# First raw-Bass version of the gated cross-attention and MoE block: Toeplitz convolution, top-2 routing with gather and scatter, and split-precision expert matmuls, all with hand-placed semaphores

A Trainium2 kernel in raw Bass, reviewed for correctness before it was run.

## The reference

~~~python
import numpy as np
import jax
import jax.numpy as jnp
def _softmax(x, axis=-1):
    return jax.nn.softmax(x, axis=axis)
def _gelu(x):
    return jax.nn.gelu(x, approximate=True)
def _silu(x):
    return jax.nn.silu(x)
def _sigmoid(x):
    return jax.nn.sigmoid(x)
def _layernorm(x, axis=-1, eps=1e-05):
    m = jnp.mean(x, axis=axis, keepdims=True)
    v = jnp.var(x, axis=axis, keepdims=True)
    return (x - m) / jnp.sqrt(v + eps)
def _scatter_add(tgt, idx, src, axis=0):
    return tgt.at[idx].add(src)
def _segment_sum(src, seg, n):
    return jax.ops.segment_sum(src, seg, n)
kernel_name = 'mk_flamingo_gated_d1_seqx_r8_4a287d'
def setup_inputs(seed: int=0):
    np.random.seed(seed)
    _w = jnp.asarray
    def _rec_inputs():
        import jax
        import jax.numpy as jnp
        _rk = jax.random.key(seed)
        x = 0.0003765 + 1 * jax.random.normal(jax.random.fold_in(_rk, 1), (8, 128, 256), jnp.float32)
        _lenS = 128 - jax.random.randint(jax.random.fold_in(_rk, 7), (8,), 0, max(1, 128 // 4) + 1, jnp.int32)
        _lenS2 = 128 - jax.random.randint(jax.random.fold_in(_rk, 8), (8,), 0, max(1, 128 // 4) + 1, jnp.int32)
        _ctx_2048P = jax.random.normal(jax.random.fold_in(_rk, 11), (8, 16, 256), jnp.float32)
        _ctx_2048c = jax.random.dirichlet(jax.random.fold_in(_rk, 511), 0.3 * jnp.ones((16,), jnp.float32), (8, 128))
        _ctx_2048t = jnp.einsum('bsk,bkd->bsd', _ctx_2048c, _ctx_2048P)
        _ctx_2048t = _ctx_2048t * jax.lax.rsqrt(jnp.mean(jnp.square(_ctx_2048t)) + 1e-12) * 0.953939
        ctx_2048 = -0.000292821 + 1.00034 * (_ctx_2048t + 0.3 * jax.random.normal(jax.random.fold_in(_rk, 611), (8, 128, 256), jnp.float32))
        _g = jax.random.normal(jax.random.fold_in(_rk, 9001), (2, 1), jnp.float32)
        _g = jnp.sign(_g) * jnp.maximum(jnp.abs(_g), 1.0) + (_g == 0) * 1.0
        g_xattn = _g[0]
        g_ffn = _g[1]
        return (x, ctx_2048, g_xattn, g_ffn)
    x, ctx_2048, g_xattn, g_ffn = _rec_inputs()
    def _L0_xattn_setup():
        import jax, jax.numpy as jnp
        import numpy as np
        key = jax.random.key(seed)
        k1, k2, k3, k4, k5 = jax.random.split(key, 5)
        B, D_MODEL, L = (2, 128, 256)
        HEAD_DIM = 8
        H = D_MODEL // HEAD_DIM
        return {'k': jax.random.normal(k1, (B, D_MODEL, L), dtype=jnp.float32), 'v': jax.random.normal(k2, (B, D_MODEL, L), dtype=jnp.float32), 'q': jax.random.normal(k3, (B, D_MODEL, L), dtype=jnp.float32), 'ssm_kernel': jax.random.normal(k4, (H, L), dtype=jnp.float32), 'D': jax.random.normal(k5, (H,), dtype=jnp.float32), 'head_dim': HEAD_DIM}
    _L0_xattn_all = _L0_xattn_setup()
    _L0_xattn_in = {k: v for k, v in _L0_xattn_all.items() if k in ('ssm_kernel', 'D')}
    del _L0_xattn_all
    def _L0_ffn_setup():
        import math
        import jax, jax.numpy as jnp
        import numpy as np
        NUM_EXPERTS = 8
        TOP_K = 2
        CAP_FACTOR = 1.25
        D_MODEL = 256
        D_HIDDEN = 1024
        B, S = (4, 256)
        key = jax.random.key(seed)
        ks = jax.random.split(key, 6)
        x = jax.random.normal(ks[0], (B, S, D_MODEL), dtype=jnp.float32)
        gating_w = jax.random.normal(ks[1], (D_MODEL, NUM_EXPERTS), dtype=jnp.float32) * (1.0 / math.sqrt(D_MODEL))
        w1 = jax.random.normal(ks[2], (NUM_EXPERTS, D_MODEL, D_HIDDEN), dtype=jnp.float32) * (1.0 / math.sqrt(D_MODEL))
        b1 = jnp.zeros((NUM_EXPERTS, D_HIDDEN), dtype=jnp.float32)
        w2 = jax.random.normal(ks[3], (NUM_EXPERTS, D_HIDDEN, D_MODEL), dtype=jnp.float32) * (1.0 / math.sqrt(D_HIDDEN))
        b2 = jnp.zeros((NUM_EXPERTS, D_MODEL), dtype=jnp.float32)
        return {'x': x, 'gating_w': gating_w, 'w1': w1, 'b1': b1, 'w2': w2, 'b2': b2}
    _L0_ffn_all = _L0_ffn_setup()
    _L0_ffn_in = {k: v for k, v in _L0_ffn_all.items() if k in ('gating_w', 'w1', 'b1', 'w2', 'b2')}
    del _L0_ffn_all
    return {'x': x, 'ctx_2048': ctx_2048, 'g_xattn': g_xattn, 'g_ffn': g_ffn, 'L0_xattn_ssm_kernel': _L0_xattn_in['ssm_kernel'], 'L0_xattn_D': _L0_xattn_in['D'], 'L0_ffn_gating_w': _L0_ffn_in['gating_w'], 'L0_ffn_w1': _L0_ffn_in['w1'], 'L0_ffn_b1': _L0_ffn_in['b1'], 'L0_ffn_w2': _L0_ffn_in['w2'], 'L0_ffn_b2': _L0_ffn_in['b2']}
def reference(x, ctx_2048, g_xattn, g_ffn, L0_xattn_ssm_kernel, L0_xattn_D, L0_ffn_gating_w, L0_ffn_w1, L0_ffn_b1, L0_ffn_w2, L0_ffn_b2):
    import jax
    import jax.numpy as jnp
    def _L0_xattn_ref(k, v, q, ssm_kernel, D, head_dim):
        import jax, jax.numpy as jnp
        import numpy as np
        B, HD, L = k.shape
        H = HD // head_dim
        fft_size = 2 * L
        k_ = k.reshape(B, H, head_dim, L)
        v_ = v.reshape(B, H, head_dim, L)
        q_ = q.reshape(B, H, head_dim, L)
        kv = jnp.einsum('bhil,bhjl->bijhl', k_, v_)
        kv_f = jnp.fft.rfft(kv, n=fft_size)
        kernel_f = jnp.fft.rfft(ssm_kernel, n=fft_size)
        y = jnp.fft.irfft(kv_f * kernel_f, n=fft_size)[..., :L]
        out = y + kv * D[None, None, None, :, None]
        out = jnp.einsum('bijhl,bhil->bjhl', out, q_)
        out = jnp.transpose(out, (0, 2, 1, 3)).reshape(B, H * head_dim, L)
        return out.astype(k.dtype)
    def _L0_ffn_ref(x, gating_w, w1, b1, w2, b2):
        import math
        import jax, jax.numpy as jnp
        import numpy as np
        NUM_EXPERTS = 8
        TOP_K = 2
        CAP_FACTOR = 1.25
        D_MODEL = 256
        D_HIDDEN = 1024
        B, S = (4, 256)
        b, s, d = x.shape
        x_flat = x.reshape(-1, d)
        T = x_flat.shape[0]
        num_items = T * TOP_K
        capacity = int(math.ceil(num_items / NUM_EXPERTS * CAP_FACTOR))
        gates = jax.nn.softmax(x_flat @ gating_w, axis=-1)
        topk_w, topk_idx = jax.lax.top_k(gates, TOP_K)
        norm_w = topk_w / (jnp.sum(topk_w, axis=-1, keepdims=True) + 1e-08)
        flat_e = topk_idx.reshape(-1)
        flat_t = jnp.repeat(jnp.arange(T, dtype=jnp.int32), TOP_K)
        flat_w = norm_w.reshape(-1)
        onehot = (flat_e[:, None] == jnp.arange(NUM_EXPERTS)[None, :]).astype(jnp.int32)
        pos_all = jnp.cumsum(onehot, axis=0) - 1
        position = jnp.take_along_axis(pos_all, flat_e[:, None].astype(jnp.int32), axis=1)[:, 0]
        valid = position < capacity
        pos_scatter = jnp.where(valid, position, capacity)
        buf = jnp.zeros((NUM_EXPERTS, capacity, d), dtype=x.dtype)
        buf = buf.at[flat_e, pos_scatter].set(x_flat[flat_t], mode='drop')
        h = jnp.maximum(jnp.einsum('ecd,edh->ech', buf, w1) + b1[:, None, :], 0.0)
        out_e = jnp.einsum('ech,ehd->ecd', h, w2) + b2[:, None, :]
        pos_gather = jnp.minimum(position, capacity - 1)
        gathered = out_e[flat_e, pos_gather]
        w_eff = jnp.where(valid, flat_w, 0.0)
        out_flat = jnp.zeros_like(x_flat).at[flat_t].add(gathered * w_eff[:, None])
        return out_flat.reshape(b, s, d)
    x = x + jnp.tanh(g_xattn[0]) * _L0_xattn_ref(ctx_2048, ctx_2048, _layernorm(x, axis=-1), L0_xattn_ssm_kernel, L0_xattn_D, 8)
    x = x + jnp.tanh(g_ffn[0]) * _L0_ffn_ref(_layernorm(x, axis=-1), L0_ffn_gating_w, L0_ffn_w1, L0_ffn_b1, L0_ffn_w2, L0_ffn_b2)
    return x
_drawn_inputs = setup_inputs
def setup_inputs(seed=0):
    import zlib
    import numpy as np
    out = dict(_drawn_inputs(seed))
    spreads = {'L0_ffn_b1': (0.0, 0.8), 'L0_ffn_b2': (0.0, 2.0)}
    factors = {'L0_ffn_gating_w': 3.597, 'L0_ffn_w1': 3.887, 'L0_ffn_w2': 3.213}
    for name, (base, spread) in spreads.items():
        noise = np.random.default_rng([zlib.crc32(name.encode()), seed]).standard_normal(out[name].shape)
        drawn = base * np.exp(spread * noise) if base else spread * noise
        out[name] = jnp.asarray(drawn.astype(out[name].dtype))
    for name, factor in factors.items():
        out[name] = (out[name] * factor).astype(out[name].dtype)
    return out
~~~

## The kernel

A first version; none has passed the check yet.

The kernel computes both gated layers in one program. Each head's long convolution becomes a Toeplitz matmul: kernel rows are written skewed to DRAM and read back as shifted tiles, with D folded into tap 0. Routing builds slot positions and a slot-to-item table with small matmuls, then gathers token rows and scatters expert rows by indirect DMA. The experts run as a software pipeline over pairs, with every fp32 operand split into float32r high and low parts so that three fast matmuls approach fp32 accuracy.

~~~python
from contextlib import ExitStack
import concourse.bass as bass
from concourse import mybir
F32 = mybir.dt.float32
F32R = mybir.dt.float32r
F16 = mybir.dt.float16
BF16 = mybir.dt.bfloat16
I32 = mybir.dt.int32
U32 = mybir.dt.uint32
ALU = mybir.AluOpType
ACT = mybir.ActivationFunctionType
AX_X = mybir.AxisListType.X
P = 128
HEAD_DIM = 8
TOP_K = 2
LN_EPS = 1e-5
NORM_EPS = 1e-8
OUT_OF_BOUNDS = 8192.0
def wait_for(engine, semaphore, value):
    if not isinstance(value, int) or value > 0:
        engine.wait_ge(semaphore, value)
def build_gated_block(nc, x, ctx, g_xattn, g_ffn, ssm_kernel, D_skip, gating_w, w1, b1, w2, b2, out):
    B, S, DM = x.shape
    H, L = ssm_kernel.shape
    E, _, HID = w1.shape
    HALVES = DM // P
    T = B * S
    CAP = -(-T * TOP_K * 5 // (E * 4))
    SLOTS = E * CAP
    TILES = SLOTS // P
    PAIRS = E // 2
    TPP = TILES // PAIRS
    CH = HID // P
    KVW = B * HEAD_DIM * HEAD_DIM
    HEAD_RING = 4
    KV_RING = 2
    HEAD_LOOPS = H // HEAD_RING
    assert S == P and H * HEAD_DIM == P and L == DM and HALVES == 2 and KVW == 512
    assert 2 * CAP == TPP * P and TPP == 5 and CH == 8
    TSLOT = 3 * P
    SKIP_B = 2 * P
    OFF_B = CAP - SKIP_B
    ROW = P + L
    skewed = nc.dram_tensor("skewed_kernels", (H, P * (ROW + 1)), F32, kind="Internal").ap()
    tokens_dram = nc.dram_tensor("tokens_dram", (T, DM), F32, kind="Internal").ap()
    picks_dram = nc.dram_tensor("picks_dram", (TOP_K * T, DM), F32, kind="Internal").ap()
    with ExitStack() as stack:
        def sb(name, shape, dt=F32):
            return stack.enter_context(nc.sbuf_tensor(name, shape, dt))
        def ps(name, shape, dt=F32):
            return stack.enter_context(nc.psum_tensor(name, shape, dt))
        def sem(name):
            return stack.enter_context(nc.semaphore(name))
        x_sb = sb("x_sb", [P, B, DM])
        ctx_sb = sb("ctx_sb", [P, B, DM])
        xn_sb = sb("xn_sb", [P, B, DM])
        ctxT = sb("ctxT", [P, HALVES, B, P])
        qT = sb("qT", [P, HALVES, B, P])
        attnT = sb("attnT", [P, HALVES, B, P])
        kern_sb = sb("kern_sb", [H, P + L])
        D_sb = sb("D_sb", [H, 1])
        toep = [sb(f"toep{i}", [P, L]) for i in range(HEAD_RING)]
        kv_space = sb("kv_space", [P, KV_RING * HALVES * KVW])
        kv = [kv_space[:, i * HALVES * KVW:(i + 1) * HALVES * KVW].rearrange("p (k c) -> p k c", k=HALVES)
              for i in range(KV_RING)]
        prod = [sb(f"prod{i}", [P, KVW]) for i in range(2)]
        xnT = [sb(f"xnT{i}", [P, HALVES, P]) for i in range(2)]
        ident = sb("ident", [P, P])
        gate_sb = sb("gate_sb", [P, HALVES, E])
        bias_rows = sb("bias_rows", [E * (CH + HALVES), P])
        biasT = sb("biasT", [P, E * (CH + HALVES)])
        gates2 = sb("gates2", [P, 2])
        tanh2 = sb("tanh2", [P, 2])
        stats = sb("stats", [P, B, 6])
        moments = sb("moments", [P, B, 2])
        rstd = sb("rstd", [P, B])
        minus_half = sb("minus_half", [P, B])
        NR = TOP_K * B
        expert_iota = sb("expert_iota", [P, E])
        tile_iota = sb("tile_iota", [P, TILES])
        col_iota = sb("col_iota", [P, P], F16)
        item_id = sb("item_id", [P, TOP_K, B])
        before = sb("before", [P, P], BF16)
        ones = sb("ones", [P, P], BF16)
        logits = sb("logits", [P, B, E])
        small = sb("small", [P, 4, B])
        probs = sb("probs", [P, B, E])
        top8 = sb("top8", [P, B, 8])
        top8_at = sb("top8_at", [P, B, 8], U32)
        chosen = sb("chosen", [P, TOP_K, B])
        onehot = sb("onehot", [P, TOP_K, B, E])
        taken = sb("taken", [P, B, E], BF16)
        before_me = sb("before_me", [P, TOP_K, B, E])
        position = sb("position", [P, TOP_K, B])
        dropped = sb("dropped", [P, TOP_K, B])
        slot = sb("slot", [P, TOP_K, B])
        slot_i = sb("slot_i", [P, TOP_K, B], I32)
        slot_tile_i = sb("slot_tile_i", [P, TOP_K, B], I32)
        slot_col_i = sb("slot_col_i", [P, TOP_K, B], I32)
        slot_tile = sb("slot_tile", [P, TOP_K, B])
        slot_col = sb("slot_col", [P, TOP_K, B])
        weight = sb("weight", [P, TOP_K, B])
        tile_hot = sb("tile_hot", [P, NR, TILES])
        tile_ids = sb("tile_ids", [P, NR, TILES], F16)
        col_hot = sb("col_hot", [P, NR, P], F16)
        table = sb("table", [P, TILES])
        table_a = sb("table_a", [P, TILES])
        table_b = sb("table_b", [P, TILES])
        source_row = sb("source_row", [P, TILES], U32)
        target_row = sb("target_row", [P, TILES], U32)
        w_raw = [[sb(f"w{m}_raw{a}", [P, HALVES * HID]) for m in (1, 2)] for a in range(2)]
        w_hi = [[sb(f"w{m}_hi{a}", [P, HALVES * HID], F32R) for m in (1, 2)] for a in range(2)]
        w_lo = [[sb(f"w{m}_lo{a}", [P, HALVES * HID], F32R) for m in (1, 2)] for a in range(2)]
        gathered = sb("gathered", [P, TPP, DM])
        in_hi = [sb(f"in_hi{a}", [P, HALVES, CAP], F32R) for a in range(2)]
        in_lo = [sb(f"in_lo{a}", [P, HALVES, CAP], F32R) for a in range(2)]
        hid = [sb(f"hid{i}", [P, CAP]) for i in range(2)]
        HR = 4
        hid_hi = [sb(f"hid_hi{i}", [P, CAP], F32R) for i in range(HR)]
        hid_lo = [sb(f"hid_lo{i}", [P, CAP], F32R) for i in range(HR)]
        outT = qT[:].rearrange("p k b c -> p (k b c)")[:, 0:HALVES * 2 * CAP].rearrange("p (k s) -> p k s", k=HALVES)
        rows = kv_space[:, 0:TPP * DM].rearrange("p (t d) -> p t d", t=TPP)
        zeros = sb("zeros", [P, DM])
        picks = [ctx_sb[:], attnT[:].rearrange("p k b c -> p (k b c)").rearrange("p (b d) -> p b d", b=B)]
        bank = [ps(f"bank{i}", [P, 512]) for i in range(8)]
        conv_bank = bank[0:4]
        turn_bank = bank[4:6]
        misc_bank = bank[6]
        pos_bank = bank[7]
        up_bank = bank[0:2]
        down_bank = [bank[2:4], bank[4:6]]
        back_bank = bank[6]
        turn_in = bank[7]
        kern_loaded = sem("kern_loaded")
        ctx_loaded = sem("ctx_loaded")
        x_loaded = sem("x_loaded")
        consts_loaded = sem("consts_loaded")
        kern_padded = sem("kern_padded")
        kern_in_dram = [sem(f"kern_in_dram{j}") for j in range(HEAD_LOOPS)]
        toep_loaded = [sem(f"toep_loaded{i}") for i in range(HEAD_RING)]
        w_loaded = [[sem(f"w{m}_loaded{a}") for m in (1, 2)] for a in range(2)]
        consts_made = sem("consts_made")
        dve_step = sem("dve_step")
        pool_step = sem("pool_step")
        act_step = sem("act_step")
        turned = sem("turned")
        turn_out = sem("turn_out")
        variance_ready = sem("variance_ready")
        rstd_ready = sem("rstd_ready")
        q_ready = sem("q_ready")
        kv_ready = sem("kv_ready")
        kv_used = sem("kv_used")
        conv_ready = sem("conv_ready")
        conv_used = sem("conv_used")
        multiplied = sem("multiplied")
        summed = sem("summed")
        back_turned = sem("back_turned")
        x2_ready = sem("x2_ready")
        xn_ready = sem("xn_ready")
        xn_stored = sem("xn_stored")
        xn_turned = sem("xn_turned")
        xnT_ready = sem("xnT_ready")
        logit_tile = sem("logit_tile")
        tanh_ready = sem("tanh_ready")
        shifted = sem("shifted")
        exp_ready = sem("exp_ready")
        taken_ready = sem("taken_ready")
        positions_ready = sem("positions_ready")
        hots_ready = sem("hots_ready")
        table_ready = sem("table_ready")
        rows_known = sem("rows_known")
        gather_a = sem("gather_a")
        gather_b = sem("gather_b")
        in_turned = sem("in_turned")
        in_hi_ready = sem("in_hi_ready")
        in_lo_ready = sem("in_lo_ready")
        w_hi_ready = sem("w_hi_ready")
        w1_lo_ready = sem("w1_lo_ready")
        w2_lo_ready = sem("w2_lo_ready")
        up_done = sem("up_done")
        down_done = sem("down_done")
        hid_ready = sem("hid_ready")
        hid_hi_ready = sem("hid_hi_ready")
        hid_lo_ready = sem("hid_lo_ready")
        outT_ready = sem("outT_ready")
        out_turned = sem("out_turned")
        row_ready = sem("row_ready")
        scattered = sem("scattered")
        zeroed = sem("zeroed")
        picks_zeroed = sem("picks_zeroed")
        picks_loaded = [sem(f"picks_loaded{k}") for k in range(TOP_K)]
        result_ready = sem("result_ready")
        stored = sem("stored")
        PIECES = 4
        PW = HALVES * HID // PIECES
        def w1_block(t, k, c):
            return t[:, k * HID + c * P:k * HID + (c + 1) * P]
        def w2_block(t, c, m):
            return t[:, c * DM + m * P:c * DM + (m + 1) * P]
        block = stack.enter_context(nc.Block())
        @block.sync
        def _(sp):
            sp.dma_start(kern_sb[:, P:P + L], ssm_kernel).then_inc(kern_loaded, 16)
            sp.dma_start(D_sb[:], D_skip.rearrange("(h a) -> h a", a=1)).then_inc(kern_loaded, 16)
            sp.dma_start(ctx_sb[:], ctx.rearrange("b s d -> s b d")).then_inc(ctx_loaded, 16)
            sp.dma_start(x_sb[:], x.rearrange("b s d -> s b d")).then_inc(x_loaded, 16)
            sp.wait_ge(kern_padded, 1)
            for j in range(HEAD_LOOPS):
                heads = slice(HEAD_RING * j, HEAD_RING * (j + 1))
                dst = bass.AP(skewed.tensor, HEAD_RING * j * P * (ROW + 1),
                              [[P * (ROW + 1), HEAD_RING], [ROW + 1, P], [1, ROW]])
                sp.dma_start(dst, kern_sb[heads, :].unsqueeze(1).broadcast_to([HEAD_RING, P, ROW])
                             ).then_inc(kern_in_dram[j], 16)
            def load_toeplitz(j, ring):
                for i in range(HEAD_RING):
                    if ring:
                        sp.wait_ge(kv_used, HEAD_RING * (j - 1) + i + 1)
                    src = skewed[bass.ds(HEAD_RING * j + i, 1), 0:P * ROW].rearrange("a (m l) -> (a m) l", m=P)
                    sp.dma_start(toep[i][:], src[:, P:P + L]).then_inc(toep_loaded[i], 16)
            sp.wait_ge(kern_in_dram[0], 16)
            load_toeplitz(0, False)
            sp.dma_start(gate_sb[:], gating_w.rearrange("(k p) e -> p k e", p=P)).then_inc(consts_loaded, 16)
            sp.dma_start(bias_rows[0:E * CH, :], b1.rearrange("e (c p) -> (e c) p", p=P)).then_inc(consts_loaded, 16)
            sp.dma_start(bias_rows[E * CH:, :], b2.rearrange("e (c p) -> (e c) p", p=P)).then_inc(consts_loaded, 16)
            sp.dma_start(gates2[:, 0:1], g_xattn.rearrange("(a b) -> a b", a=1).broadcast_to([P, 1])
                         ).then_inc(consts_loaded, 16)
            sp.dma_start(gates2[:, 1:2], g_ffn.rearrange("(a b) -> a b", a=1).broadcast_to([P, 1])
                         ).then_inc(consts_loaded, 16)
            def load_weights(g, a):
                n = 2 * g + a
                sp.dma_start(w_raw[a][0][:].rearrange("p (k h) -> p k h", k=HALVES),
                             w1[bass.ds(n, 1)].rearrange("e (k p) h -> p (e k) h", p=P)
                             ).then_inc(w_loaded[a][0], 16)
                sp.dma_start(w_raw[a][1][:].rearrange("p (c d) -> p c d", c=CH),
                             w2[bass.ds(n, 1)].rearrange("e (c p) d -> p (e c) d", p=P)
                             ).then_inc(w_loaded[a][1], 16)
            load_weights(0, 0)
            load_weights(0, 1)
            for j in range(1, HEAD_LOOPS):
                sp.wait_ge(kern_in_dram[j], 16)
            with sp.Fori(1, HEAD_LOOPS) as j:
                load_toeplitz(j, True)
            sp.wait_ge(zeroed, 1)
            for k in range(TOP_K):
                sp.dma_start(picks_dram[k * T:(k + 1) * T].rearrange("(b s) d -> s b d", s=S),
                             zeros[:].unsqueeze(1).broadcast_to([P, B, DM])
                             ).then_inc(picks_zeroed, 16)
            for b in range(B):
                sp.wait_ge(xn_ready, b + 1)
                sp.dma_start(tokens_dram[b * S:(b + 1) * S, :], xn_sb[:, b, :]).then_inc(xn_stored, 16)
            with sp.Fori(1, PAIRS) as g:
                for a in range(2):
                    sp.wait_ge(w1_lo_ready, PIECES * (2 * g + a - 1))
                    sp.wait_ge(w2_lo_ready, PIECES * (2 * g + a - 1))
                    load_weights(g, a)
            sp.wait_ge(scattered, 16 * TILES)
            for k in range(TOP_K):
                sp.dma_start(picks[k], picks_dram[k * T:(k + 1) * T].rearrange("(b s) d -> s b d", s=S)
                             ).then_inc(picks_loaded[k], 16)
            for b in range(B):
                sp.wait_ge(result_ready, b + 1)
                sp.dma_start(out[b], xn_sb[:, b, :]).then_inc(stored, 16)
            sp.wait_ge(stored, 16 * B)
        @block.gpsimd
        def _(pool):
            nc.gpsimd.memset(ident[:], 0.0).then_inc(pool_step, 1)
            nc.gpsimd.memset(ones[:], 1.0).then_inc(pool_step, 1)
            pool.wait_ge(pool_step, 2)
            nc.gpsimd.affine_select(out=ident[:], in_=ident[:], pattern=[[-1, P]], compare_op=ALU.not_equal,
                                    fill=1.0, base=0, channel_multiplier=1).then_inc(consts_made, 1)
            nc.gpsimd.affine_select(out=before[:], in_=ones[:], pattern=[[1, P]], compare_op=ALU.is_gt,
                                    fill=0.0, base=0, channel_multiplier=-1).then_inc(consts_made, 1)
            nc.gpsimd.iota(expert_iota[:], [[1, E]], base=0, channel_multiplier=0,
                           allow_small_or_imprecise_dtypes=True).then_inc(consts_made, 1)
            nc.gpsimd.iota(tile_iota[:], [[1, TILES]], base=0, channel_multiplier=0,
                           allow_small_or_imprecise_dtypes=True).then_inc(consts_made, 1)
            nc.gpsimd.iota(col_iota[:], [[1, P]], base=0, channel_multiplier=0,
                           allow_small_or_imprecise_dtypes=True).then_inc(consts_made, 1)
            nc.gpsimd.iota(item_id[:], [[T, TOP_K], [S, B]], base=1, channel_multiplier=1,
                           allow_small_or_imprecise_dtypes=True).then_inc(consts_made, 1)
            nc.gpsimd.memset(minus_half[:], -0.5).then_inc(pool_step, 1)
            nc.gpsimd.memset(zeros[:], 0.0).then_inc(zeroed, 1)
            def make_kv(j, first):
                for i in range(HEAD_RING):
                    h = HEAD_RING * j + i
                    if not first or i >= KV_RING:
                        pool.wait_ge(kv_used, h - KV_RING + 1)
                    for half in range(HALVES):
                        c = ctxT[:, half, :, bass.ds(HEAD_DIM * h, HEAD_DIM)]
                        shape = [P, B, HEAD_DIM, HEAD_DIM]
                        nc.gpsimd.tensor_tensor(
                            kv[i % KV_RING][:, half, :].rearrange("p (b j i) -> p b j i", b=B, j=HEAD_DIM),
                            c.unsqueeze(3).broadcast_to(shape), c.unsqueeze(2).broadcast_to(shape),
                            ALU.mult).then_inc(kv_ready, 1)
            def inverse_deviation(count):
                pool.wait_ge(variance_ready, count)
                nc.gpsimd.tensor_tensor(rstd[:], rstd[:], minus_half[:], ALU.pow).then_inc(rstd_ready, 1)
            pool.wait_ge(pool_step, 3)
            inverse_deviation(1)
            pool.wait_ge(turn_out, 4)
            make_kv(0, True)
            with pool.Fori(1, HEAD_LOOPS) as j:
                make_kv(j, False)
            def w2_split(n, a):
                for q in range(PIECES):
                    pool.wait_ge(w_hi_ready, 2 * PIECES * n + PIECES + q + 1)
                    cols = slice(q * PW, (q + 1) * PW)
                    nc.gpsimd.tensor_tensor(w_lo[a][1][:, cols], w_raw[a][1][:, cols],
                                            w_hi[a][1][:, cols].bitcast(F32), ALU.subtract
                                            ).then_inc(w2_lo_ready, 1)
            last_token = nc.gpsimd.to_reg(T - 1)
            last_pick = nc.gpsimd.to_reg(TOP_K * T - 1)
            def gather(g):
                for t in range(TPP):
                    nc.gpsimd.indirect_dma_start(
                        gathered[:, t, :], None, tokens_dram,
                        bass.IndirectOffsetOnAxis(ap=source_row[:, TPP * g + t:TPP * g + t + 1], axis=0),
                        bounds_check=last_token, oob_is_err=False).then_inc(gather_a if t < 3 else gather_b, 16)
            def scatter(g, t):
                pool.wait_ge(row_ready, TPP * g + t + 1)
                nc.gpsimd.indirect_dma_start(
                    picks_dram, bass.IndirectOffsetOnAxis(ap=target_row[:, TPP * g + t:TPP * g + t + 1], axis=0),
                    rows[:, t, :], None,
                    bounds_check=last_pick, oob_is_err=False).then_inc(scattered, 16)
            w2_split(0, 0)
            inverse_deviation(2)
            pool.wait_ge(xn_stored, 16 * B)
            pool.wait_ge(rows_known, 2)
            gather(0)
            pool.wait_ge(picks_zeroed, 16 * TOP_K)
            for g in range(PAIRS):
                w2_split(2 * g + 1, 1)
                if g > 0:
                    for t in range(2, TPP):
                        scatter(g - 1, t)
                if g < PAIRS - 1:
                    pool.wait_ge(in_turned, HALVES * (2 * g + 2))
                    gather(g + 1)
                    w2_split(2 * g + 2, 0)
                for t in range(2):
                    scatter(g, t)
            for t in range(2, TPP):
                scatter(PAIRS - 1, t)
        @block.tensor
        def _(pe):
            def turn(use, src, half, b0):
                wait_for(pe, turn_out, use - 1)
                for q in range(4):
                    b = b0 + q
                    last = pe.transpose(turn_bank[use % 2][:, q * P:(q + 1) * P],
                                        src[:, b, half * P:(half + 1) * P], ident[:])
                last.then_inc(turned, 1)
            pe.wait_ge(consts_made, 1)
            pe.wait_ge(ctx_loaded, 16)
            use = 0
            for half in range(HALVES):
                for b0 in (0, 4):
                    turn(use, ctx_sb, half, b0)
                    use += 1
            for half in range(HALVES):
                for b0 in (0, 4):
                    pe.wait_ge(q_ready, B)
                    turn(use, xn_sb, half, b0)
                    use += 1
            pe.wait_ge(consts_loaded, 16 * 5)
            NB = E * (CH + HALVES)
            pe.transpose(misc_bank[:, 0:NB], bias_rows[:], ident[0:NB, 0:NB]).then_inc(turned, 1)
            def convolve(j, first):
                for i in range(HEAD_RING):
                    h = HEAD_RING * j + i
                    pe.wait_ge(toep_loaded[i], 16 * (j + 1))
                    pe.wait_ge(kv_ready, HALVES * (h + 1))
                    y0, y1 = conv_bank[2 * (i % 2)], conv_bank[2 * (i % 2) + 1]
                    k = kv[i % KV_RING]
                    if not first or i >= 2:
                        pe.wait_ge(conv_used, HALVES * (h - 1))
                    pe.matmul(y0[:], toep[i][:, 0:P], k[:, 0, :], start=True, stop=True).then_inc(conv_ready, 1)
                    pe.matmul(y1[:], toep[i][:, P:L], k[:, 0, :], start=True, stop=False)
                    pe.matmul(y1[:], toep[i][:, 0:P], k[:, 1, :], start=False, stop=True).then_inc(kv_used, 1)
            convolve(0, True)
            with pe.Fori(1, HEAD_LOOPS) as j:
                convolve(j, False)
            pe.wait_ge(summed, HALVES * H)
            for b in range(B):
                for half in range(HALVES):
                    last = pe.transpose(conv_bank[b // 2][:, (b % 2) * DM + half * P:(b % 2) * DM + (half + 1) * P],
                                        attnT[:, half, b, :], ident[:])
                last.then_inc(back_turned, 1)
            def gate_tile(b):
                pe.wait_ge(xnT_ready, b + 1)
                for half in range(HALVES):
                    last = pe.matmul(pos_bank[:, 256 + b * E:256 + (b + 1) * E], xnT[b % 2][:, half, :],
                                     gate_sb[:, half, :], start=(half == 0), stop=(half == HALVES - 1))
                last.then_inc(logit_tile, 1)
            for b in range(B):
                pe.wait_ge(xn_ready, b + 1)
                if b == 0:
                    pe.wait_ge(turn_out, 8)
                if b >= 2:
                    pe.wait_ge(xnT_ready, b - 1)
                for half in range(HALVES):
                    last = pe.transpose(turn_bank[b % 2][:, half * P:(half + 1) * P],
                                        xn_sb[:, b, half * P:(half + 1) * P], ident[:])
                last.then_inc(xn_turned, 1)
                if b >= 1:
                    gate_tile(b - 1)
            gate_tile(B - 1)
            pe.wait_ge(taken_ready, 1)
            flat = taken[:].rearrange("p b e -> p (b e)")
            for b in range(B - 1):
                pe.matmul(pos_bank[:, (b + 1) * E:B * E], ones[:],
                          taken[:, b:b + 1, :].broadcast_to([P, B - 1 - b, E]),
                          start=(b == 0), stop=False, skip_group_check=True)
            pe.matmul(pos_bank[:, 0:B * E], before[:], flat, start=False, stop=True, skip_group_check=True
                      ).then_inc(positions_ready, 1)
            pe.wait_ge(hots_ready, NR + 1)
            for r in range(NR):
                last = pe.matmul(misc_bank[:, 128:128 + TILES], col_hot[:, r, :], tile_ids[:, r, :],
                                 start=(r == 0), stop=(r == NR - 1))
            last.then_inc(table_ready, 1)
            def inputs(g, a, half):
                if half == 0:
                    pe.wait_ge(gather_a, 16 * 3 * (g + 1))
                    if a == 1:
                        pe.wait_ge(gather_b, 16 * 2 * (g + 1))
                n2 = 2 * (2 * g + a) + half
                wait_for(pe, in_lo_ready, n2)
                t0 = 0 if a == 0 else 2
                for t in range(3):
                    last = pe.transpose(turn_in[:, t * P:(t + 1) * P],
                                        gathered[:, t0 + t, half * P:(half + 1) * P], ident[:])
                last.then_inc(in_turned, 1)
            def up(n, a, c):
                if c == 0:
                    pe.wait_ge(in_lo_ready, HALVES * (n + 1))
                    pe.wait_ge(w_hi_ready, 2 * PIECES * n + PIECES)
                    pe.wait_ge(w1_lo_ready, PIECES * (n + 1))
                wait_for(pe, hid_ready, CH * n + c - 1)
                bankc = up_bank[c % 2][:, 0:CAP]
                for k in range(HALVES):
                    hi, lo = w1_block(w_hi[a][0], k, c), w1_block(w_lo[a][0], k, c)
                    pe.matmul(bankc, hi, in_hi[a][:, k, :], start=(k == 0), stop=False)
                    pe.matmul(bankc, hi, in_lo[a][:, k, :], start=False, stop=False)
                    last = pe.matmul(bankc, lo, in_hi[a][:, k, :], start=False, stop=(k == HALVES - 1))
                last.then_inc(up_done, 1)
            def down(n, a, c):
                if c == 0:
                    pe.wait_ge(w_hi_ready, 2 * PIECES * (n + 1))
                    pe.wait_ge(w2_lo_ready, PIECES * (n + 1))
                    wait_for(pe, outT_ready, n - 1)
                pe.wait_ge(hid_lo_ready, CH * n + c + 1)
                for m in range(HALVES):
                    hi, lo = w2_block(w_hi[a][1], c, m), w2_block(w_lo[a][1], c, m)
                    bankm = down_bank[a][m][:, 0:CAP]
                    pe.matmul(bankm, hi, hid_hi[c % HR][:], start=(c == 0), stop=False)
                    pe.matmul(bankm, hi, hid_lo[c % HR][:], start=False, stop=False)
                    last = pe.matmul(bankm, lo, hid_hi[c % HR][:], start=False, stop=(c == CH - 1))
                last.then_inc(down_done, 1)
            def back(g, t):
                if t == 0:
                    pe.wait_ge(outT_ready, 2 * g + 1)
                if t == 2:
                    pe.wait_ge(outT_ready, 2 * g + 2)
                wait_for(pe, row_ready, TPP * g + t)
                for half in range(HALVES):
                    last = pe.transpose(back_bank[:, half * P:(half + 1) * P],
                                        outT[:, half, t * P:(t + 1) * P], ident[:])
                last.then_inc(out_turned, 1)
            def pair(g, first, last):
                for a in range(2):
                    n = 2 * g + a
                    for c in range(CH):
                        up(n, a, c)
                        if c >= 2:
                            down(n, a, c - 2)
                        elif a == 1 or not first:
                            down(n - 1, 1 - a, c + CH - 2)
                        if a == 0 and not first and 3 <= c < 6:
                            back(g - 1, c - 1)
                        if a == 1 and 3 <= c < 5:
                            back(g, c - 3)
                        if 4 <= c < 6 and a == 0:
                            inputs(g, 1, c - 4)
                        if 4 <= c < 6 and a == 1 and not last:
                            inputs(g + 1, 0, c - 4)
            pe.wait_ge(rows_known, 2)
            inputs(0, 0, 0)
            inputs(0, 0, 1)
            pair(0, True, False)
            with pe.Fori(1, PAIRS - 1) as g:
                pair(g, False, False)
            pair(PAIRS - 1, False, True)
            down(E - 1, 1, CH - 2)
            down(E - 1, 1, CH - 1)
            for t in range(2, TPP):
                back(PAIRS - 1, t)
        @block.scalar
        def _(act):
            act.wait_ge(consts_loaded, 16 * 5)
            nc.scalar.activation(tanh2[:], gates2[:], ACT.Tanh).then_inc(tanh_ready, 1)
            for use in range(8):
                dst = ctxT if use < 4 else qT
                half, b0 = (use % 4) // 2, 4 * (use % 2)
                act.wait_ge(turned, use + 1)
                nc.scalar.copy(dst[:, half, b0:b0 + 4, :].rearrange("p b c -> p (b c)"),
                               turn_bank[use % 2][:]).then_inc(turn_out, 1)
            act.wait_ge(turned, 9)
            nc.scalar.copy(biasT[:], misc_bank[:, 0:E * (CH + HALVES)]).then_inc(act_step, 1)
            def split(g, a, piece):
                m, q = piece // PIECES, piece % PIECES
                n = 2 * g + a
                if q == 0:
                    act.wait_ge(w_loaded[a][m], 16 * (g + 1))
                    if m == 0:
                        wait_for(act, up_done, CH * (n - 1))
                    else:
                        wait_for(act, down_done, CH * (n - 1))
                cols = slice(q * PW, (q + 1) * PW)
                nc.scalar.copy(w_hi[a][m][:, cols], w_raw[a][m][:, cols]).then_inc(w_hi_ready, 1)
            def input_high(g, a, half):
                n2 = 2 * (2 * g + a) + half
                act.wait_ge(in_turned, n2 + 1)
                if half == 0:
                    wait_for(act, up_done, CH * (2 * g + a - 1))
                off = 0 if a == 0 else OFF_B
                nc.scalar.copy(in_hi[a][:, half, :], turn_in[:, off:off + CAP]).then_inc(in_hi_ready, 1)
            def hidden(n, c):
                act.wait_ge(up_done, CH * n + c + 1)
                wait_for(act, hid_lo_ready, CH * n + c - 1)
                nc.scalar.activation(hid[c % 2][:], up_bank[c % 2][:, 0:CAP], ACT.Relu,
                                     bias=biasT[:, bass.ds(CH * n + c, 1)]).then_inc(hid_ready, 1)
            def output(n, a, g):
                act.wait_ge(down_done, CH * (n + 1))
                wait_for(act, out_turned, TPP * g)
                for m in range(HALVES):
                    last = nc.scalar.activation(outT[:, m, a * CAP:(a + 1) * CAP], down_bank[a][m][:, 0:CAP],
                                                ACT.Identity, bias=biasT[:, bass.ds(E * CH + HALVES * n + m, 1)])
                last.then_inc(outT_ready, 1)
            for piece in range(2 * PIECES):
                split(0, 0, piece)
            for b in range(B):
                act.wait_ge(xn_turned, b + 1)
                if b >= 2:
                    act.wait_ge(logit_tile, b - 1)
                nc.scalar.copy(xnT[b % 2][:].rearrange("p k s -> p (k s)"), turn_bank[b % 2][:, 0:DM]
                               ).then_inc(xnT_ready, 1)
            act.wait_ge(shifted, 1)
            nc.scalar.activation(probs[:], logits[:], ACT.Exp).then_inc(exp_ready, 1)
            act.wait_ge(act_step, 1)
            input_high(0, 0, 0)
            input_high(0, 0, 1)
            def pair(g, first, last):
                for a in range(2):
                    n = 2 * g + a
                    for c in range(CH):
                        hidden(n, c)
                        if c == 1 and (a == 1 or not first):
                            output(n - 1, 1 - a, g if a == 1 else g - 1)
                        if c >= 1 and not (last and a == 1):
                            g2, a2 = (g, 1) if a == 0 else (g + 1, 0)
                            split(g2, a2, c - 1)
                            if c == CH - 1:
                                split(g2, a2, c)
                            if 4 <= c < 6:
                                input_high(g2, a2, c - 4)
            pair(0, True, False)
            with act.Fori(1, PAIRS - 1) as g:
                pair(g, False, False)
            pair(PAIRS - 1, False, True)
            output(E - 1, 1, PAIRS - 1)
        @block.vector
        def _(dve):
            steps = [0]
            def step(ins):
                steps[0] += 1
                ins.then_inc(dve_step, 1)
                dve.wait_ge(dve_step, steps[0])
            step(nc.vector.memset(kern_sb[:, 0:P], 0.0))
            dve.wait_ge(kern_loaded, 32)
            nc.vector.tensor_tensor(kern_sb[:, P:P + 1], kern_sb[:, P:P + 1], D_sb[:], ALU.add
                                    ).then_inc(kern_padded, 1)
            def normalize(ready, count):
                for b in range(B):
                    last = nc.vector.bn_stats(stats[:, b, :], x_sb[:, b, :])
                step(last)
                for b in range(B):
                    last = nc.vector.bn_aggr(moments[:, b, :], stats[:, b, :])
                step(last)
                nc.vector.tensor_scalar(rstd[:], moments[:, :, 1], LN_EPS, None, ALU.add).then_inc(variance_ready, 1)
                dve.wait_ge(rstd_ready, count)
                for b in range(B):
                    nc.vector.tensor_scalar(xn_sb[:, b, :], x_sb[:, b, :], moments[:, b, 0:1], rstd[:, b:b + 1],
                                            ALU.subtract, ALU.mult).then_inc(ready, 1)
            dve.wait_ge(x_loaded, 16)
            normalize(q_ready, 1)
            def add_up(j, first):
                for i in range(HEAD_RING):
                    h = HEAD_RING * j + i
                    for half in range(HALVES):
                        k = HALVES * i + half
                        done = HALVES * HEAD_RING * j + k
                        if half == 0:
                            dve.wait_ge(conv_ready, h + 1)
                        else:
                            dve.wait_ge(kv_used, h + 1)
                        if not first or k >= 2:
                            dve.wait_ge(summed, done - 1)
                        q = qT[:, half, :, bass.ds(HEAD_DIM * h, HEAD_DIM)]
                        nc.vector.tensor_tensor(
                            prod[k % 2][:].rearrange("p (b j i) -> p b j i", b=B, j=HEAD_DIM),
                            conv_bank[k % 4][:].rearrange("p (b j i) -> p b j i", b=B, j=HEAD_DIM),
                            q.unsqueeze(2).broadcast_to([P, B, HEAD_DIM, HEAD_DIM]), ALU.mult
                        ).then_inc(conv_used, 1)
                        dve.wait_ge(conv_used, done + 1)
                        nc.vector.tensor_reduce(
                            attnT[:, half, :, bass.ds(HEAD_DIM * h, HEAD_DIM)],
                            prod[k % 2][:].rearrange("p (b j i) -> p b j i", b=B, j=HEAD_DIM),
                            AX_X, ALU.add).then_inc(summed, 1)
            dve.wait_ge(turn_out, 8)
            add_up(0, True)
            with dve.Fori(1, HEAD_LOOPS) as j:
                add_up(j, False)
            dve.wait_ge(tanh_ready, 1)
            for b in range(B):
                dve.wait_ge(back_turned, 2 * (b // 2) + 2)
                last = nc.vector.scalar_tensor_tensor(
                    out=x_sb[:, b, :], in0=conv_bank[b // 2][:, (b % 2) * DM:(b % 2 + 1) * DM],
                    scalar=tanh2[:, 0:1], in1=x_sb[:, b, :], op0=ALU.mult, op1=ALU.add)
            step(last)
            normalize(xn_ready, 2)
            dve.wait_ge(logit_tile, B)
            lg = pos_bank[:, 256:256 + B * E].rearrange("p (b e) -> p b e", b=B)
            bc = [P, B, E]
            step(nc.vector.tensor_reduce(small[:, 0, :], lg, AX_X, ALU.max))
            nc.vector.tensor_tensor(logits[:], lg, small[:, 0, :].unsqueeze(2).broadcast_to(bc), ALU.subtract
                                    ).then_inc(shifted, 1)
            dve.wait_ge(exp_ready, 1)
            step(nc.vector.tensor_reduce(small[:, 1, :], probs[:], AX_X, ALU.add))
            step(nc.vector.reciprocal(small[:, 2, :], small[:, 1, :]))
            step(nc.vector.tensor_tensor(probs[:], probs[:], small[:, 2, :].unsqueeze(2).broadcast_to(bc), ALU.mult))
            for b in range(B):
                last = nc.vector.max(top8[:, b, :], probs[:, b, :])
            step(last)
            for b in range(B):
                last = nc.vector.max_index(top8_at[:, b, :], top8[:, b, :], probs[:, b, :])
            step(last)
            step(nc.vector.tensor_copy(chosen[:].rearrange("p k b -> p b k"), top8_at[:, :, 0:TOP_K]))
            dve.wait_ge(consts_made, 6)
            for k in range(TOP_K):
                last = nc.vector.tensor_tensor(onehot[:, k], chosen[:, k, :].unsqueeze(2).broadcast_to(bc),
                                               expert_iota[:].unsqueeze(1).broadcast_to(bc), ALU.is_equal)
            step(last)
            nc.vector.tensor_tensor(taken[:], onehot[:, 0], onehot[:, 1], ALU.add).then_inc(taken_ready, 1)
            dve.wait_ge(positions_ready, 1)
            pos = pos_bank[:, 0:B * E].rearrange("p (b e) -> p b e", b=B)
            for k in range(TOP_K):
                last = nc.vector.tensor_tensor(before_me[:, k], onehot[:, k], pos, ALU.mult)
            step(last)
            step(nc.vector.tensor_reduce(position[:], before_me[:], AX_X, ALU.add))
            step(nc.vector.tensor_scalar(dropped[:], position[:], float(CAP), OUT_OF_BOUNDS, ALU.is_ge, ALU.mult))
            step(nc.vector.scalar_tensor_tensor(out=slot[:], in0=chosen[:], scalar=float(CAP), in1=position[:],
                                                op0=ALU.mult, op1=ALU.add))
            step(nc.vector.tensor_tensor(slot[:], slot[:], dropped[:], ALU.add))
            step(nc.vector.tensor_copy(slot_i[:], slot[:]))
            nc.vector.tensor_scalar(slot_tile_i[:], slot_i[:], 7, None, ALU.logical_shift_right)
            step(nc.vector.tensor_scalar(slot_col_i[:], slot_i[:], P - 1, None, ALU.bitwise_and))
            nc.vector.tensor_copy(slot_tile[:], slot_tile_i[:])
            step(nc.vector.tensor_copy(slot_col[:], slot_col_i[:]))
            cols = slot_col[:].rearrange("p k b -> p (k b)")
            for r in range(NR):
                nc.vector.tensor_scalar(col_hot[:, r, :], col_iota[:], cols[:, r:r + 1], None, ALU.is_equal
                                        ).then_inc(hots_ready, 1)
            bt = [P, NR, TILES]
            step(nc.vector.tensor_tensor(tile_hot[:], slot_tile[:].rearrange("p k b -> p (k b)").unsqueeze(2).broadcast_to(bt),
                                         tile_iota[:].unsqueeze(1).broadcast_to(bt), ALU.is_equal))
            nc.vector.tensor_tensor(tile_ids[:], tile_hot[:],
                                    item_id[:].rearrange("p k b -> p (k b)").unsqueeze(2).broadcast_to(bt),
                                    ALU.mult).then_inc(hots_ready, 1)
            dve.wait_ge(table_ready, 1)
            step(nc.vector.tensor_copy(table[:], misc_bank[:, 128:128 + TILES]))
            nc.vector.tensor_scalar(table_a[:], table[:], float(T), -float(T), ALU.is_gt, ALU.mult)
            step(nc.vector.tensor_scalar(table_b[:], table[:], 1.0, -1.0, ALU.max, ALU.add))
            nc.vector.tensor_tensor(source_row[:], table_b[:], table_a[:], ALU.add).then_inc(rows_known, 1)
            step(nc.vector.tensor_scalar(table_b[:], table[:], 0.0, OUT_OF_BOUNDS, ALU.is_equal, ALU.mult))
            step(nc.vector.tensor_tensor(table_b[:], table_b[:], table[:], ALU.add))
            nc.vector.tensor_scalar(target_row[:], table_b[:], 1.0, None, ALU.subtract).then_inc(rows_known, 1)
            both = top8[:, :, 0:TOP_K].rearrange("p b k -> p k b")
            step(nc.vector.tensor_tensor(small[:, 3, :], both[:, 0, :], both[:, 1, :], ALU.add))
            step(nc.vector.tensor_scalar(small[:, 3, :], small[:, 3, :], NORM_EPS, None, ALU.add))
            step(nc.vector.reciprocal(small[:, 3, :], small[:, 3, :]))
            step(nc.vector.tensor_tensor(weight[:], both, small[:, 3, :].unsqueeze(1).broadcast_to([P, TOP_K, B]),
                                         ALU.mult))
            step(nc.vector.tensor_scalar(dropped[:], position[:], float(CAP), tanh2[:, 1:2], ALU.is_lt, ALU.mult))
            step(nc.vector.tensor_tensor(weight[:], weight[:], dropped[:], ALU.mult))
            def w1_split(g, a, q):
                n = 2 * g + a
                dve.wait_ge(w_hi_ready, 2 * PIECES * n + q + 1)
                cols = slice(q * PW, (q + 1) * PW)
                nc.vector.tensor_tensor(w_lo[a][0][:, cols], w_raw[a][0][:, cols],
                                        w_hi[a][0][:, cols].bitcast(F32), ALU.subtract).then_inc(w1_lo_ready, 1)
            def input_low(g, a, half):
                n2 = 2 * (2 * g + a) + half
                dve.wait_ge(in_hi_ready, n2 + 1)
                off = 0 if a == 0 else OFF_B
                nc.vector.tensor_tensor(in_lo[a][:, half, :], turn_in[:, off:off + CAP],
                                        in_hi[a][:, half, :].bitcast(F32), ALU.subtract).then_inc(in_lo_ready, 1)
            def hidden_split(n, c):
                dve.wait_ge(hid_ready, CH * n + c + 1)
                wait_for(dve, down_done, CH * n + c - HR + 1)
                nc.vector.tensor_copy(hid_hi[c % HR][:], hid[c % 2][:]).then_inc(hid_hi_ready, 1)
                dve.wait_ge(hid_hi_ready, CH * n + c + 1)
                nc.vector.tensor_tensor(hid_lo[c % HR][:], hid[c % 2][:], hid_hi[c % HR][:].bitcast(F32),
                                        ALU.subtract).then_inc(hid_lo_ready, 1)
            def row_tile(g, t):
                dve.wait_ge(out_turned, TPP * g + t + 1)
                if t == 0:
                    wait_for(dve, scattered, 16 * TPP * g)
                nc.vector.tensor_copy(rows[:, t, :], back_bank[:, 0:DM]).then_inc(row_ready, 1)
            for q in range(PIECES):
                w1_split(0, 0, q)
            input_low(0, 0, 0)
            input_low(0, 0, 1)
            def pair(g, first, last):
                for a in range(2):
                    n = 2 * g + a
                    for c in range(CH):
                        hidden_split(n, c)
                        if a == 0 and not first and 3 <= c < 6:
                            row_tile(g - 1, c - 1)
                        if a == 1 and 3 <= c < 5:
                            row_tile(g, c - 3)
                        if c >= 1 and not (last and a == 1):
                            g2, a2 = (g, 1) if a == 0 else (g + 1, 0)
                            if c <= PIECES:
                                w1_split(g2, a2, c - 1)
                            if 4 <= c < 6:
                                input_low(g2, a2, c - 4)
            pair(0, True, False)
            with dve.Fori(1, PAIRS - 1) as g:
                pair(g, False, False)
            pair(PAIRS - 1, False, True)
            for t in range(2, TPP):
                row_tile(PAIRS - 1, t)
            dve.wait_ge(picks_loaded[0], 16)
            for b in range(B):
                last = nc.vector.scalar_tensor_tensor(out=x_sb[:, b, :], in0=picks[0][:, b, :],
                                                      scalar=weight[:, 0, b:b + 1], in1=x_sb[:, b, :],
                                                      op0=ALU.mult, op1=ALU.add)
            step(last)
            dve.wait_ge(picks_loaded[1], 16)
            for b in range(B):
                nc.vector.scalar_tensor_tensor(out=xn_sb[:, b, :], in0=picks[1][:, b, :],
                                               scalar=weight[:, 1, b:b + 1], in1=x_sb[:, b, :],
                                               op0=ALU.mult, op1=ALU.add).then_inc(result_ready, 1)
_INS = ['x', 'ctx_2048', 'g_xattn', 'g_ffn', 'L0_xattn_ssm_kernel', 'L0_xattn_D', 'L0_ffn_gating_w',
        'L0_ffn_w1', 'L0_ffn_b1', 'L0_ffn_w2', 'L0_ffn_b2']
def kernel(**inputs):
    import numpy as np
    import concourse.bacc as bacc
    from concourse.bass_utils import run_bass_kernel_spmd
    nc = bacc.Bacc("TRN2", target_bir_lowering=False, num_devices=1)
    arrays, args = {}, []
    for name in _INS:
        a = np.ascontiguousarray(inputs[name])
        arrays[f"in_{name}"] = a
        args.append(nc.dram_tensor(f"in_{name}", a.shape, mybir.dt.from_np(a.dtype), kind="ExternalInput").ap())
    out = nc.dram_tensor("out", arrays["in_x"].shape, F32, kind="ExternalOutput").ap()
    build_gated_block(nc, *args, out)
    result = run_bass_kernel_spmd(nc, [arrays], core_ids=[0])
    return result.results[0]["out"]
~~~

## The check

The check is the build for the chip, then a run in the instruction-level simulator with its race detector on. The run must end, and the outputs must be finite and agree with the reference within bounds. The ways it can end:

A. it passes
B. a data race: two accesses to the same memory (SBUF, PSUM or DRAM) that nothing orders, a PSUM bank conflict among them
C. a semaphore race: a wait that different increments can meet, or an increment or clear that is not ordered with a wait and can change what the wait sees
D. deadlock or hang: instructions wait on each other for ever, whether the build finds the cycle, the simulator stops, or the run times out
E. NaN or inf turns up in an output or on the way
F. wrong values: finite, but they differ from the reference by more than the check allows
G. a read of memory that was never written or still holds another tile's data, or an access out of bounds
H. the build refuses the kernel: no space, an operand or instruction that the hardware rules do not allow, or a check of the builder such as low-precision accumulation
I. the chip stops the program with an error

## The review, before the run

**Space.** The SBUF tensors add up to about 208,800 bytes per partition. The Trainium skill's SBUF page leaves about 208 KiB (212,992) usable, so they fit with roughly 4 KB spare. PSUM is exactly eight 2 KiB banks.

**Toeplitz.** Row m is written at `m*385` and read at `m*384 + l` with l in 128..383. The column read is `l-m`, in 1..383, so the unwritten gap element is never touched. The result is kernel[l-m], or zero for l<m. Reloads wait `kv_used >= 4(j-1)+i+1`, the last matmul that reads that ring slot.

**Convolution.**
- `kv` reuse waits `kv_used >= h-1`, and conv bank reuse waits `conv_used >= 2(h-1)`. Both name head h-2.
- `prod` reuse waits `summed >= done-1`.
- DVE reads half 1 only after `kv_used >= h+1`.

**PSUM banks.**
- Back-transposes share a bank by twos, and DVE waits `2*(b//2)+2`, so PE is out of the bank before it reads.
- Bank 7 holds logits, then positions, then `turn_in`. `taken_ready` and `rows_known` separate these uses.
- In the position sum, the first matmul writes columns 8..63 with start and clears the whole bank's bits. The last, with start=False over 0..63, therefore overwrites 0..7 and adds elsewhere. This matches the zero-region rule on the Trainium skill's PSUM page.
- `turn_in` passes PE→ACT→DVE→PE through `in_turned`, `in_hi_ready` and `in_lo_ready`. ACT and DVE never read it together.

**Routing.**
- A token's two experts differ, so counting earlier tokens equals the reference cumsum.
- Item ids reach 2048, which is exact in fp16.
- Dropped items get slot ≥ 8192 and match no tile. Empty slots gather row 0 and scatter to 8191, which the bounds check skips.
- `picks_dram` is zeroed before any scatter (`picks_zeroed >= 32`).

**Expert counts**, with idx = 8n+c:
- Up bank waits `hid_ready >= idx-1`, `hid` waits `hid_lo_ready >= idx-1`, and `hid_hi` waits `down_done >= idx-3`. These match ring depths 2, 2 and 4.
- `w_hi` reuse waits `up_done` or `down_done >= 8(n-1)`; `w_raw` reload waits both lo counters at `4(n-1)`.
- `gathered` reuse waits `in_turned >= 4g+4`. `rows` waits `scattered >= 80g`, and no later scatter can contribute because each needs a newer `row_ready`.
- `outT` writes wait `out_turned >= 5g`, so the shared tile 2 is safe.

**Deadlock.** At c=4, ACT waits for PE's `inputs`. PE needs hidden c=2, the row tile from c=3, and a gather issued after `in_turned`. Pool's `scatter(g-1, 2..4)` comes before its wait for the next gather, and DVE's `row_tile(g,0)` depends on those scatters. No cycle found.

**Aliases.** `outT`/`qT`, `rows`/`kv_space` and `picks`/`ctx_sb`/`attnT` are all ordered through PE and `scattered`.

**DMA semaphores.** Every semaphore shared by several transfers is waited at the full total of the transfers that can have been issued by then.

**Same-engine hazards.** Most DVE read-after-write goes through `step`, whose last-instruction form relies on in-order completion. One write-after-read is bare: `source_row` reads `table_b` and the next instruction rewrites it. That order is safe on an in-order engine.

**Numerics.** Convolution and gating stay fp32, and the experts use a three-term split. A top-2 flip needs a logit gap near 1e-5, about a 1% chance over 1024 tokens.

**Least trusted.** The consecutive `scatter` calls all name the whole `picks_dram` as destination with no Pool wait on `scattered` between them. Their rows are disjoint, so only a checker that ignores the indices would object. Next come builder questions:
- `"a (m l) -> (a m) l"` merges a size-1 dim with an incompatible stride.
- A 3-D broadcast moving operand meets a 2-D output in the position matmul.
- Pool is asked for `pow` and for float32r output.

Nothing traced through the code shows an actual fault.

A 54, B 14, C 4, D 4, E 4, F 6, G 2, H 11, I 1.
Forecast: A.

## The result

The version failed with a data race.

~~~text
RaceCondition: Single-core race (core 0)
WRITE(table_b) without proper synchronization with prior op READ(table_b) which is DVE instruction #182, but this WRITE is only synchronized with DVE instructions through #181.
Prior Instruction I-2419 : DVE TensorTensor wait:S[dve_step]>=25 out=[dt.uint32@source_row_set:[[20, 128], [1, 20]]] in=[dt.float32@table_b_set:[[20, 128], [1, 20]], dt.float32@table_a_set:[[20, 128], [1, 20]]] op=AluOpType.add  update:S[rows_known]++1
Current Instruction I-2420 : DVE TensorScalarPtr out=[dt.float32@table_b_set:[[20, 128], [1, 20]]] in=[dt.float32@table_set:[[20, 128], [1, 20]], 0, 8192] op0=AluOpType.is_equal reverse0=False op1=AluOpType.mult reverse1=False apply_transpose=False is_tensor_scalar_addr=False is_scalar_tensor_tensor=False is_tensor_tensor_scan=False negate_second_output=False  update:S[dve_step]++1
~~~

## The repair

A later version passed the same check. Against the failing version:

~~~diff
--- before.py
+++ after.py
@@ -106,6 +106,8 @@
         table = sb("table", [P, TILES])
         table_a = sb("table_a", [P, TILES])
         table_b = sb("table_b", [P, TILES])
+        table_c = sb("table_c", [P, TILES])
+        table_d = sb("table_d", [P, TILES])
         source_row = sb("source_row", [P, TILES], U32)
         target_row = sb("target_row", [P, TILES], U32)
         w_raw = [[sb(f"w{m}_raw{a}", [P, HALVES * HID]) for m in (1, 2)] for a in range(2)]
@@ -681,9 +683,9 @@
             nc.vector.tensor_scalar(table_a[:], table[:], float(T), -float(T), ALU.is_gt, ALU.mult)
             step(nc.vector.tensor_scalar(table_b[:], table[:], 1.0, -1.0, ALU.max, ALU.add))
             nc.vector.tensor_tensor(source_row[:], table_b[:], table_a[:], ALU.add).then_inc(rows_known, 1)
-            step(nc.vector.tensor_scalar(table_b[:], table[:], 0.0, OUT_OF_BOUNDS, ALU.is_equal, ALU.mult))
-            step(nc.vector.tensor_tensor(table_b[:], table_b[:], table[:], ALU.add))
-            nc.vector.tensor_scalar(target_row[:], table_b[:], 1.0, None, ALU.subtract).then_inc(rows_known, 1)
+            step(nc.vector.tensor_scalar(table_c[:], table[:], 0.0, OUT_OF_BOUNDS, ALU.is_equal, ALU.mult))
+            step(nc.vector.tensor_tensor(table_d[:], table_c[:], table[:], ALU.add))
+            nc.vector.tensor_scalar(target_row[:], table_d[:], 1.0, None, ALU.subtract).then_inc(rows_known, 1)
             both = top8[:, :, 0:TOP_K].rearrange("p b k -> p k b")
             step(nc.vector.tensor_tensor(small[:, 3, :], both[:, 0, :], both[:, 1, :], ALU.add))
             step(nc.vector.tensor_scalar(small[:, 3, :], small[:, 3, :], NORM_EPS, None, ALU.add))
~~~

## Which parts matter

Each of these was run through the same check:

- only the part of the repair at lines 109 to 109 (from `source_row = sb("source_row", [P, TILES], U32)`) of the failing version: failed with a data race, as before

## Why

The fault is in three consecutive DVE instructions of the row-table code.

`step(nc.vector.tensor_scalar(table_b[:], table[:], 1.0, -1.0, ALU.max, ALU.add))` writes `table_b`. It is the 25th use of `step` on DVE in code order. The helper increments `dve_step` and then waits on it, which is the `wait:S[dve_step]>=25` that the tool prints on the next instruction, I-2419.

I-2419 is `nc.vector.tensor_tensor(source_row[:], table_b[:], table_a[:], ALU.add).then_inc(rows_known, 1)`. It reads `table_b` and is not wrapped in `step`. It signals only `rows_known`, and the two engines that wait on that semaphore are Pool and PE, each with `wait_ge(rows_known, 2)`. DVE never waits on it.

I-2420 is `step(nc.vector.tensor_scalar(table_b[:], table[:], 0.0, OUT_OF_BOUNDS, ALU.is_equal, ALU.mult))`. It overwrites the same 20 columns of `table_b`. `step` places its wait after the instruction it wraps, so nothing waits between I-2419 and I-2420, and the tool prints no wait on I-2420.

The last thing DVE waited for is therefore the 25th step. The message says the same: the write is synchronized "only … through #181", while the read of `table_b` is #182. This is a write-after-read hazard on one engine with no semaphore between the two instructions.

**The repair.** The line that removes the race is the one that sends I-2420's result to `table_c`. With all three changed lines in place, `table_b` has one writer and one later reader, and nothing writes it again. The conflicting pair of accesses no longer exists, so this cures the hazard and does not merely hide it. The two instructions may still overlap, but they share no bytes that either one writes. `target_row` must then read from the new chain, so the other two changed lines follow.

**What is not essential.** `table_d` has no visible part in the race. The failing version's line `step(nc.vector.tensor_tensor(table_b[:], table_b[:], table[:], ALU.add))` updates in place and follows a step. The passing version keeps the same form in `step(nc.vector.tensor_tensor(slot[:], slot[:], dropped[:], ALU.add))`. Keeping the sum in `table_c` should pass too (not run).

The declarations at line 109 do nothing alone: that part was run and failed with a data race as before. They are needed only because the three changed lines use the names. The changed lines cannot be built without them, and no run of them alone is shown.

A smaller repair with no new tensor would be `dve.wait_ge(rows_known, 1)` after the `source_row` instruction (not run). Wrapping that instruction in `step` while keeping its `rows_known` increment would need a second semaphore update on it, which nothing above shows to be allowed.

**What the evidence does not settle.** No run shows whether the simulated values were wrong, since the detector stopped the program first. The complete repair passed the whole check, so no second fault that this check can see lay in the unchanged code.

## On a chip

Nothing shown measures a bare write-after-read between two DVE instructions, so harm on the chip is not settled. The Trainium skill's page "VectorE: DVE Perf Modes" measures stale data only for read-after-write without a semaphore, and says an instruction that is not held can start before its predecessor has finished. If the write did overtake the read, the code shows that `source_row` would be computed from 0 or 8192 in place of the item's zero-based number, and the gather would fetch wrong rows or skip them.

## The review in hindsight

The review found the exact pair and then dismissed it: "One write-after-read is bare: `source_row` reads `table_b` and the next instruction rewrites it. That order is safe on an in-order engine." It named the cause and forecast A, giving B 14.

The unchecked assumption was that issue order on one engine counts as an ordering for the race detector. The kernel itself treats this hazard as needing a wait. In `add_up`, DVE runs `dve.wait_ge(summed, done - 1)` before it overwrites `prod[k % 2]`, and the previous reader of that buffer is DVE's own `tensor_reduce`. The review listed that wait as a check passed, yet did not ask why the same pattern on `table_b` had none. Asking which semaphore the `source_row` read signals would have given `rows_known`, on which DVE never waits.

The place it trusted least, the scatters into `picks_dram`, is unchanged in the passing version. So are the three builder questions it raised. The `step(last)` form, on which it relied to cover the earlier instructions in a group, also stands unchanged in that version, which passed the check.

## What to carry to other kernels

In hand-synchronized code, check write-after-read on a single engine as strictly as read-after-write: for each scratch tensor that is written again, find the wait between its last reader and the new write. A helper that waits after its own instruction puts no wait between that instruction and the neighbour before it. When a reader signals another engine instead of the usual step counter, look at the very next writer of its inputs. Here, giving the second value its own small tensor removed the hazard without an added wait.
